# A change to a kernel

A Trainium2 kernel in raw Bass. Each change is traced through the code before it is run; then its result is given, and at the end why.

## The inputs

The reference program's inputs, by name, type and shape:

~~~text
L0_attn_x: float32 [2, 1024, 256]
L0_attn_W_kv_down: float32 [256, 64]
L0_attn_W_k_nope: float32 [64, 512]
L0_attn_W_k_rope: float32 [64, 256]
L0_attn_W_v: float32 [64, 512]
L0_attn_W_q_down: float32 [256, 192]
L0_attn_W_q_nope: float32 [192, 2048]
L0_attn_W_q_rope: float32 [192, 1024]
L0_attn_W_o: float32 [2048, 256]
L0_ffn_w1: float32 [1024, 256]
L0_ffn_b1: float32 [1024]
L0_ffn_w2: float32 [256, 1024]
L0_ffn_b2: float32 [256]
~~~

## The kernel

This version passes the check below. Parts that the changes do not touch are left out, as marked.

~~~python
from contextlib import ExitStack
import concourse.bass as bass
from concourse import mybir
P = 128
B, T, D = 2, 1024, 256
H, HKV = 16, 4
ROPE, NOPE, VD = 64, 128, 128
LAT, QR = 64, 192
INNER = 1024
LN_EPS, Q_EPS, QMAX = 1e-5, 1e-8, 127.0
SCALE = float(ROPE + NOPE) ** -0.5
MAGIC = 12582912.0
MASKED = -1e30
LOWEST = -3e38
N = B * T
NT = T // P
TT = N // P
REP = H // HKV
STEPS = B * REP
CH = 512
VC = LAT + 1
F32, F32R, F16, BF16, U32 = (mybir.dt.float32, mybir.dt.float32r, mybir.dt.float16, mybir.dt.bfloat16,
                             mybir.dt.uint32)
ALU, ACT, AX = mybir.AluOpType, mybir.ActivationFunctionType, mybir.AxisListType
def score_chunks():
    chunks = []
    for j in range(NT):
        q, left = j * P, T - j * P
        while left:
            w = left if left <= CH else (CH if left - CH >= 2 * P else left - 2 * P)
            chunks.append((j, q - P, 2 * P, P) if w == P else (j, q, w, w))
            q, left = q + w, left - w
    return chunks
KEY_BANKS = ((0, 1), (2, 5))
WVO_BANKS = (0, 1, 2, 5)
FT_BANKS = (0, 1, 2, 5, 6)
CHUNKS = score_chunks()
NC = len(CHUNKS)
ENDS = [max(c for c, x in enumerate(CHUNKS) if x[0] == j) + 1 for j in range(NT)]
SBANKS, PFRING, PRING = 3, 4, 4
assert NC % SBANKS == 0 and NC % PFRING == 0 and NT % PRING == 0
MAX_UNITS = [[(7, 0)], [(6, 0)], [(5, 0)], [(4, 0)], [(3, 0), (2, CH)], [(1, 0), (0, CH)]]
NU = len(MAX_UNITS)
USES = NU + 1
MAX_SLOT = {0: (1, 2), 1: (1, 3), 2: (1, 4), 3: (1, 5), 5: (1, 6), 6: (2, 0), 7: (2, 1)}
assert [u for _, u in sorted((m * -NT + slot, u) for slot, (m, u) in MAX_SLOT.items())] == list(range(USES))
QHI_SLOT = 4
MISC = [
# ... lines 49 to 53 left out
MISC_TURN = B * sum(len(m) for m in MISC)
MISC_BASE = 6
def misc_index(s, kind, k):
    n = sum(len(MISC[t % REP]) for t in range(s))
    return n + [x[1:] for x in MISC[s % REP]].index((kind, k))
def build(nc, x, w_kv_down, w_k_nope, w_k_rope, w_v, w_q_down, w_q_nope, w_q_rope, w_o, w1, b1, w2, b2,
          cos_rows, sin_rows, out):
    with ExitStack() as ctx:
        def sb(name, shape, dt, where=ctx):
            return where.enter_context(nc.sbuf_tensor(name, shape, dt))
        def sem(name):
            return ctx.enter_context(nc.semaphore(name))
        wq_dram = nc.dram_tensor("wq_split", [H, P, 4 * P], F32).ap()
        kr_dram = nc.dram_tensor("k_rotated", [B, HKV, ROPE, 2, T], F32).ap()
        acc = sb("acc", [P, TT, D], F32)
# ... lines 69 to 89 left out
        sm = {}
# ... lines 91 to 100 left out
        def ps(name, shape):
            return ctx.enter_context(nc.psum_tensor(name, shape, F32))
# ... lines 103 to 131 left out
        w1_sb, w2_sb = (w[:, :, :, :].bitcast(F32).rearrange("p h k m -> p (h k m)").rearrange("p (t n) -> p t n", t=t)
                        for w, t in zip(w_split, (INNER // P, D // P)))
        w1q = wqr_a[:, :, :].rearrange("p h r -> p (h r)").bitcast(BF16).rearrange("p (t d) -> p t d", d=D)
        w2q = wqr_r[:, :, :].rearrange("p h r -> p (h r)").bitcast(BF16).rearrange("p (t d) -> p t d", d=INNER)
# ... lines 136 to 172 left out
        S = {n: sem(n) for n in names}
# ... lines 174 to 183 left out
        NPART = 4
        PT = TT // NPART
        def q_of(m):
            return (m % STEPS) // REP, m % REP
        @block.sync
        def _(sp):
            def load_x(t):
                sp.dma_start(acc[:, t * PT:(t + 1) * PT, :], x_tok[:, t * PT:(t + 1) * PT, :]).then_inc(x_parts[t], 16)
            def load_wqn(g):
                c = slice(g * REP * NOPE, (g + 1) * REP * NOPE)
                sp.dma_start(wqn_a[g % 2][:, :], w_q_nope[0:P, c]).then_inc(wqn_in[g % 2], 16)
                sp.dma_start(wqn_r[g % 2][:, :], w_q_nope[P:QR, c]).then_inc(wqn_in[g % 2], 16)
# ... lines 196 to 210 left out
            for g in range(HKV):
# ... lines 212 to 215 left out
                sp.wait_ge(S["wqr_lo"], 2 * (g + 1))
                sp.wait_ge(S["wqk_hi"], 3 * (g + 1))
                sp.wait_ge(S["wqk_lo"], 3 * (g + 1))
                sp.dma_start(wq_dram[g * REP:(g + 1) * REP].rearrange("h p (k m) -> p h k m", k=4),
                             w_split[g % 2][:, :, :, :].bitcast(F32)).then_inc(wq_stored[g % 2], 16)
            sp.wait_ge(S["down_psum"], 2 * NPART)
            sp.wait_ge(S["wkr_split"], 3)
            sp.wait_ge(S["wqk_psum"], HKV)
            sp.wait_ge(wq_stored[0], 16 * 2)
            for r in range(REP):
                sp.dma_start(wq[r][:, :, :].bitcast(F32), wq_dram[r].rearrange("p (k m) -> p k m", k=4)).then_inc(wq_in[r], 16)
            sp.dma_start(w1_sb, w1.rearrange("(p t) n -> p t n", p=P)).then_inc(S["w12_in"], 16)
            sp.wait_ge(wq_stored[1], 16 * 2)
            sp.dma_start(w2_sb, w2.rearrange("(t p) n -> p t n", p=P)).then_inc(S["w12_in"], 16)
            def store_keys(n):
                gp, t = n // 4, n % 4
                b, cb = t // 2, slice(t % 2 * CH, (t % 2 + 1) * CH)
                sp.wait_ge(S["kr_hi"], n + 1)
                sp.wait_ge(S["kr_lo"], n + 1)
                sp.dma_start(kr_dram[b, 2 * gp:2 * gp + 2, :, :, cb].rearrange("g r k t -> (g r) k t"),
                             k_split[n % 2][:, :, :].bitcast(F32)).then_inc(kr_stored[n % 2], 16)
            for b in range(B):
                for n in range(2 * b, 2 * b + 2):
                    store_keys(n)
# ... lines 240 to 243 left out
            sp.wait_ge(S["xq_done"], 1)
            sp.wait_ge(S["xt_psum"], 2 * NPART)
            sp.dma_start(acc[:, :, :], x_tok).then_inc(S["acc_in"], 16)
            for n in range(4, 8):
                store_keys(n)
# ... lines 249 to 251 left out
            def row_of_maxima(n, s):
                sp.wait_ge(S["m_cast_done"], n + 1)
                for k in range(2):
                    sp.dma_start(m_row[s % 2][k:k + 1, :], m_cast[:, k, :]).then_inc(S["m_row_in"], 16)
# ... lines 256 to 288 left out
        def _(pool):
# ... lines 290 to 305 left out
            def weight_low(g):
                hs, ws = slice(g * REP, (g + 1) * REP), w_split[g % 2]
                pool.wait_ge(S["wqr_hi"], 2 * (g + 1))
                for k, w in enumerate((wqr_a, wqr_r)):
                    pool.tensor_tensor(ws[:, :, 2 * k + 1, 0:ROPE], w[:, hs, :], ws[:, :, 2 * k, 0:ROPE], ALU.subtract)\
                        .then_inc(S["wqr_lo"], 1)
            for t in range(NPART):
                c = slice(PT * t, PT * t + PT)
                pool.wait_ge(S["var_done"], t + 1)
                pool.tensor_tensor(sm["rstd"][:, c], sm["var_eps"][:, c], sm["half"], ALU.pow).then_inc(S["rstd_done"], 1)
                if t == 2:
                    weight_low(0)
            for g in range(1, HKV):
                weight_low(g)
            pool.wait_ge(S["xmax_done"], 1)
            pool.partition_all_reduce(sm["xall"], sm["xrow"], P, bass.bass_isa.ReduceOp.max).then_inc(S["xall_done"], 1)
            for n in range(4):
                pool.wait_ge(S["kr_ab"], 2 * n + 2)
                pool.tensor_tensor(kt_a[n % 2][:, :], kt_a[n % 2][:, :], kt_b[:, :], ALU.add).then_inc(S["kr_sum"], 1)
                pool.wait_ge(S["kr_hi"], n + 1)
                pool.tensor_tensor(k_split[n % 2][:, 1, :], kt_a[n % 2][:, :], k_split[n % 2][:, 0, :], ALU.subtract)\
                    .then_inc(S["kr_lo"], 1)
            pool.wait_ge(S["kr_lo"], 4)
            HR = ROPE // 2
            def rotate(n, s, used):
                raw = q_raw[s % 2]
                pool.wait_ge(S["misc_used"], used)
                pool.tensor_tensor(q_swap[0:HR, :], raw[HR:ROPE, :], sin_sb[HR:ROPE, :], ALU.mult)\
                    .then_inc(S["pool_step"], 1)
                pool.wait_ge(S["pool_step"], 4 * n - 3)
                pool.tensor_tensor(q_swap[HR:ROPE, :], raw[0:HR, :], sin_sb[0:HR, :], ALU.mult)\
                    .then_inc(S["pool_step"], 1)
                pool.wait_ge(S["pool_step"], 4 * n - 2)
                pool.tensor_tensor(raw[0:ROPE, :], raw[0:ROPE, :], cos_sb[0:ROPE, :], ALU.mult)\
                    .then_inc(S["pool_step"], 1)
                pool.wait_ge(S["pool_step"], 4 * n - 1)
                pool.tensor_tensor(raw[0:ROPE, :], raw[0:ROPE, :], q_swap[:, :], ALU.add).then_inc(S["pool_step"], 1)
                pool.wait_ge(S["pool_step"], 4 * n)
                pool.sem_inc(S["rotated"], 1)
            def query_low(n, s):
                pool.wait_ge(S["qhi_done"], n + 1)
                pool.tensor_tensor(q_lo[s % 2][:, :], q_raw[s % 2][:, :], q_hi[s % 4][:, :], ALU.subtract)\
                    .then_inc(S["qlo_done"], 1)
                pool.wait_ge(S["qlo_done"], n + 1)
            pool.wait_ge(S["rotated"], 1)
            rotate(1, 1, 4)
            query_low(0, 0)
            query_low(1, 1)
            rotate(2, 2, 6)
            pool.sem_inc(S["prep_pool"], 1)
            for s in ("prep_pe", "prep_act", "prep_dve", "prep_sp"):
                pool.wait_ge(S[s], 1)
            pool.memset(o_norm[:, :, :], 0.0).then_inc(S["fill_o"], 1)
            pool.memset(o_hi[0][:, :].bitcast(F32), 0.0).then_inc(S["fill_o"], 1)
            pool.memset(o_lo[0][:, :].bitcast(F32), 0.0).then_inc(S["fill_o"], 1)
            pool.wait_ge(S["fill_o"], 3)
            with pool.Fori(0, HKV) as g:
                for s in range(STEPS):
# ... lines 364 to 369 left out
            pool.wait_ge(S["f_hrow"], 1)
            pool.partition_all_reduce(sm["hall"], sm["hrow"], P, bass.bass_isa.ReduceOp.max).then_inc(S["f_hall"], 1)
        @block.scalar
        def _(act):
# ... lines 374 to 380 left out
            def xt(t):
                for k in range(2):
                    act.wait_ge(S["xt_psum"], 2 * t + k + 1)
                    if t >= 2:
                        act.wait_ge(S["down_psum"], 2 * (t - 1))
                    act.activation(xt_hi[t % 2][:, k, :], bank[2 * (t % 2) + k], ACT.Copy)\
                       .then_inc(S["xt_hi_done"], 1)
            def down(t):
                b, c, cb = t // 2, slice(t * CH, (t + 1) * CH), slice(t % 2 * CH, (t % 2 + 1) * CH)
                ranks, rest = bank[2 * (t % 2)], bank[2 * (t % 2) + 1]
                act.wait_ge(S["down_psum"], 2 * t + 1)
                act.activation(qc_hi[:, c], ranks, ACT.Copy).then_inc(S["down_hi"], 1)
                act.wait_ge(S["down_psum"], 2 * t + 2)
                act.activation(qc_rest[0:LAT, c], rest[0:LAT, :], ACT.Copy).then_inc(S["down_hi"], 1)
                act.activation(k_hi[b][LAT:P, cb], rest[LAT:P, :], ACT.Copy).then_inc(S["down_hi"], 1)
                act.activation(kv_f[LAT:P, c], rest[LAT:P, :], ACT.Copy).then_inc(S["down_hi"], 1)
            def weight_turned(g):
                if g:
                    act.wait_ge(S["wqk_psum"], g)
                for k in range(2):
                    act.wait_ge(S["wqt_psum"], 2 * g + k + 1)
                    act.activation(wqn_t[:, 2 * k:2 * k + 2, :],
                                   bank[4 + k][:, 0:2 * QR].rearrange("p (h q) -> p h q", q=QR), ACT.Copy)\
                       .then_inc(S["wqt_copied"], 1)
# ... lines 405 to 422 left out
            for t in range(NPART):
# ... lines 424 to 429 left out
                if t + 2 < NPART:
                    xt(t + 2)
            def keys_high(n):
                act.wait_ge(S["kr_sum"], n + 1)
                if n >= 2:
                    act.wait_ge(kr_stored[n % 2], 16 * (n // 2))
                act.activation(k_split[n % 2][:, 0, :], kt_a[n % 2][:, :], ACT.Copy).then_inc(S["kr_hi"], 1)
            def query(n, s, idx, k):
                act.wait_ge(S["misc_full"], idx + 1)
                if k == 0 and n is not None:
                    act.wait_ge(S["qlo_done"], n - 1)
                act.activation(q_raw[s % 2][:, k * CH:(k + 1) * CH], misc[:, :], ACT.Copy).then_inc(S["misc_used"], 1)
            def query_high(n, s):
                act.wait_ge(S["rotated"], n + 1)
                act.activation(q_hi[s % 4][:, :], q_raw[s % 2][:, :], ACT.Copy).then_inc(S["qhi_done"], 1)
            def both_chunks(m):
                for k in range(2):
                    query(m if m == 2 else None, m, 2 * m + k, k)
            def turned_integers(i):
                act.wait_ge(S["ft_psum"], i + 1)
                src = bank[FT_BANKS[i % len(FT_BANKS)]].bitcast(BF16)
                if i < 4:
                    dst = qx_t[:, i // 2, (i % 2) * T:(i % 2 + 1) * T]
                elif i < 6:
                    dst = w1_t[:, i - 4, :]
                else:
                    dst, src = w2_t[:, 4 * (i - 6):4 * (i - 5), :], src.rearrange("p (t n) -> p t n", n=D)
                act.activation(dst, src, ACT.Copy).then_inc(S["ft_copied"], 1)
            def weight_integers(k, w, q, name, tiles):
                act.wait_ge(S["w_scaled"], 1)
                for t in range(tiles):
                    ins = act.activation(w[:, t, :], w[:, t, :], ACT.Copy, scale=sm["rw1s" if k == 0 else "rw2s"][:, t:t + 1],
                                         bias=MAGIC)
                ins.then_inc(S["w_rounded"], 1)
                act.wait_ge(S["wqr_lo"], 2 * HKV)
                act.wait_ge(S["w_rounded"], k + 1)
                act.activation(q, w, ACT.Copy, bias=-MAGIC).then_inc(S[name], 1)
            keys_high(0)
            keys_high(1)
            both_chunks(0)
            keys_high(2)
            keys_high(3)
            both_chunks(1)
            query_high(0, 0)
            for k in range(2):
                act.wait_ge(S["kvt_psum"], k + 1)
                act.activation(kv_tok[:, 8 * k:8 * k + 8, 0:LAT], bank[5 + k].rearrange("p (t l) -> p t l", l=LAT),
                               ACT.Copy).then_inc(S["kvt_hi"], 1)
            act.wait_ge(S["x_rounded"], 1)
            act.activation(xq, acc[:, :, :], ACT.Copy, bias=-MAGIC).then_inc(S["xq_done"], 1)
            keys_high(4)
            weight_integers(0, w1_sb, w1q, "w1q_done", INNER // P)
            for n in range(5, 8):
                keys_high(n)
            query_high(1, 1)
            for k in range(4):
                act.wait_ge(S["wvo_psum"], k + 1)
                act.activation(wvo_hi[:, 2 + 2 * k:4 + 2 * k, :], bank[WVO_BANKS[k]].rearrange("p (h n) -> p h n", n=D),
                               ACT.Copy, scale=sm["kpow"]).then_inc(S["wvo_hi_done"], 1)
            both_chunks(2)
            weight_integers(1, w2_sb, w2q, "w2q_done", D // P)
            for i in range(8):
                turned_integers(i)
            act.wait_ge(S["ft_copied"], 8)
            act.sem_inc(S["prep_act"], 1)
            act.sem_inc(S["exp_done"], SBANKS)
            for s in ("prep_pe", "prep_dve", "prep_pool", "prep_sp"):
                act.wait_ge(S[s], 1)
            def turn_high(pair, k, idx):
                act.wait_ge(S["misc_full"], idx + 1)
                act.activation(o_hi[pair][:, k * CH:(k + 1) * CH], misc[:, :], ACT.Copy).then_inc(S["o_hi_done"], 1)
# ... lines 501 to 546 left out
        def _(dve):
            step = [0]
            def chained(ins):
                step[0] += 1
                ins.then_inc(S["dve_step"], 1)
                dve.wait_ge(S["dve_step"], step[0])
            mv = sm["mean_var"].rearrange("p (t k) -> p t k", k=2)
            def statistics(t):
                dve.wait_ge(x_parts[t], 16)
                for i in range(PT):
                    ins = dve.bn_stats(bnst[:, i, :], acc[:, PT * t + i, :])
                chained(ins)
                for i in range(PT):
                    ins = dve.bn_aggr(mv[:, PT * t + i, :], bnst[:, i, :])
                chained(ins)
                dve.tensor_scalar(sm["var_eps"][:, PT * t:PT * t + PT], mv[:, PT * t:PT * t + PT, 1], LN_EPS, None,
                                  ALU.add).then_inc(S["var_done"], 1)
            def layernorm(t):
                dve.wait_ge(S["rstd_done"], t + 1)
                for i in range(PT):
                    k = PT * t + i
                    ins = dve.tensor_scalar(acc[:, k, :], acc[:, k, :], mv[:, k, 0:1], sm["rstd"][:, k:k + 1],
                                            ALU.subtract, ALU.mult)
                ins.then_inc(S["xn_done"], 1)
            def swapped_key_weights():
                dve.wait_ge(S["wkr_in"], 16)
                halves = wkr[LAT:P, 0:2, :].rearrange("p k (g a r) -> p k g a r", g=HKV, a=2)
                for a in range(2):
                    ins = dve.tensor_scalar(halves[:, 1, :, a, :], halves[:, 0, :, 1 - a, :], -1.0, None, ALU.mult)
                    if a == 0:
                        chained(ins)
                ins.then_inc(S["wkr_split"], 1)
            def xt_low(t):
                for k in range(2):
                    dve.wait_ge(S["xt_hi_done"], 2 * t + k + 1)
                    dve.tensor_tensor(xt_lo[t % 2][:, k, :], bank[2 * (t % 2) + k], xt_hi[t % 2][:, k, :], ALU.subtract)\
                       .then_inc(S["xt_lo_done"], 1)
            def down_low(t):
                b, c, cb = t // 2, slice(t * CH, (t + 1) * CH), slice(t % 2 * CH, (t % 2 + 1) * CH)
                ranks, rest = bank[2 * (t % 2)], bank[2 * (t % 2) + 1]
                dve.wait_ge(S["down_hi"], 4 * t + 1)
                dve.tensor_tensor(qc_lo[:, c], ranks, qc_hi[:, c], ALU.subtract).then_inc(S["down_lo"], 1)
                dve.wait_ge(S["down_hi"], 4 * t + 4)
                dve.tensor_tensor(qc_rest[LAT:P, c], rest[0:LAT, :], qc_rest[0:LAT, c], ALU.subtract)\
                   .then_inc(S["down_lo"], 1)
                dve.tensor_tensor(k_lo[b][LAT:P, cb], rest[LAT:P, :], k_hi[b][LAT:P, cb], ALU.subtract)\
                   .then_inc(S["down_lo"], 1)
            def weight_low(g):
                ws = w_split[g % 2]
                dve.wait_ge(S["wqk_hi"], 3 * (g + 1))
                pk = bank[6].rearrange("p (k h l) -> p k h l", k=2, l=LAT)
                dve.tensor_tensor(ws[:, :, 1, ROPE:P], pk[:, 0], ws[:, :, 0, ROPE:P], ALU.subtract)\
                   .then_inc(S["wqk_lo"], 1)
                for o in (0, LAT):
                    dve.tensor_tensor(ws[o:o + LAT, :, 3, ROPE:P], pk[0:LAT, 1], ws[o:o + LAT, :, 2, ROPE:P],
                                      ALU.subtract).then_inc(S["wqk_lo"], 1)
# ... lines 603 to 607 left out
            def largest(t):
                dve.wait_ge(S["xn_done"], t + 1)
                dve.tensor_reduce(sm["xmax"][:, t:t + 1], acc[:, PT * t:PT * t + PT, :].rearrange("p t d -> p (t d)"),
                                  AX.X, ALU.max, apply_absolute_value=True).then_inc(S["xpart_done"], 1)
            layernorm(1)
            xt_low(0)
# ... lines 614 to 633 left out
            largest(3)
            dve.wait_ge(S["xpart_done"], NPART)
            dve.tensor_reduce(sm["xrow"], sm["xmax"], AX.X, ALU.max).then_inc(S["xmax_done"], 1)
            down_low(3)
            weight_low(3)
            def keys_products(n):
                cb = slice(n % 2 * CH, (n % 2 + 1) * CH)
                dve.wait_ge(S["kr_psum"], n + 1)
                if n >= 2:
                    dve.wait_ge(S["kr_lo"], n - 1)
                dve.tensor_tensor(kt_a[n % 2][:, :], bank[KEY_BANKS[n % 2][0]], cos_sb[:, cb], ALU.mult).then_inc(S["kr_ab"], 1)
                if n >= 1:
                    dve.wait_ge(S["kr_sum"], n)
                dve.tensor_tensor(kt_b[:, :], bank[KEY_BANKS[n % 2][1]], sin_sb[:, cb], ALU.mult).then_inc(S["kr_ab"], 1)
            def latent_powers():
                chained(dve.tensor_reduce(sm["kmax"][LAT:P, 0:1], kv_f[LAT:P, :], AX.X, ALU.max, apply_absolute_value=True))
                chained(dve.tensor_scalar(sm["kmax"][LAT:P, 1:2], sm["kmax"][LAT:P, 0:1], 1e-30, None, ALU.max))
                chained(dve.tensor_single_scalar(sm["kpow"][LAT:P, :].bitcast(U32), sm["kmax"][LAT:P, 1:2].bitcast(U32),
                                                 0x7F800000, ALU.bitwise_and))
                chained(dve.tensor_copy(sm["kpow"][0:LAT, :], sm["kpow"][LAT:P, :]))
                chained(dve.reciprocal(sm["rkpow"][LAT:P, :], sm["kpow"][LAT:P, :]))
                dve.tensor_scalar(kv_f[LAT:P, :], kv_f[LAT:P, :], sm["rkpow"][LAT:P, :], None, ALU.mult)\
                   .then_inc(S["kv_pow"], 1)
            mcol = sm["mcol"].rearrange("p (k i) -> p k i", k=2)
            def maxima(n, s, u):
                dve.wait_ge(S["max_done"], USES * n + (u + 1))
                dve.memset(sm["tick"], 0.0)
                for i, o in MAX_UNITS[u]:
                    w = (i + 1) * P
                    ins = dve.tensor_tensor_reduce(junk[:, o:o + w], pmax[:, o:o + w], cmask[:, T - w:T], 1.0, LOWEST,
                                                   ALU.add, ALU.max, mcol[:, s % 2, i:i + 1])
                ins.then_inc(S["max_read"], 1)
            def cast_maxima(n):
                dve.wait_ge(S["max_done"], USES * n + USES)
                dve.wait_ge(S["m_row_in"], 32 * n)
                dve.tensor_scalar(m_cast[:, 0, :], pmax[0:NT, 0:P], -1.0, None, ALU.mult).then_inc(S["m_split"], 1)
                dve.wait_ge(S["m_split"], n + 1)
                dve.scalar_tensor_tensor(out=m_cast[:, 1, :], in0=pmax[0:NT, 0:P], scalar=-1.0, in1=m_cast[:, 0, :],
                                         op0=ALU.mult, op1=ALU.subtract).then_inc(S["m_cast_done"], 1)
                dve.wait_ge(S["m_cast_done"], n + 1)
                dve.sem_inc(S["max_read"], 1)
            def pmax_use(n, s, u):
                if u < NU:
                    maxima(n, s, u)
                else:
                    cast_maxima(n)
            def normalise(n2, pv, half, odd, turned):
                hb = head[half][:, 0:4 * VC].rearrange("p (t c) -> p t c", c=VC)
                rc = sm["recip"][:, 4 * half:4 * half + 4]
                dve.wait_ge(S["pv_done"], pv)
                dve.reciprocal(rc, hb[:, :, LAT]).then_inc(S["norm_step"], 1)
                dve.wait_ge(S["norm_step"], n2)
                if turned is not None:
                    dve.wait_ge(S["misc_full"], turned)
                dve.tensor_tensor(o_norm[:, 4 * half:4 * half + 4, LAT * odd:LAT * odd + LAT], hb[:, :, 0:LAT],
                                  rc.unsqueeze(2).broadcast_to([P, 4, LAT]), ALU.mult).then_inc(S["head_read"], 1)
            def turn_low(pair, k, nth):
                dve.wait_ge(S["o_hi_done"], nth)
                c = slice(k * CH, (k + 1) * CH)
                dve.tensor_tensor(o_lo[pair][:, c], misc[:, :], o_hi[pair][:, c], ALU.subtract).then_inc(S["misc_used"], 1)
            def add_out(b, k, idx):
                dve.wait_ge(S["misc_full"], idx + 1)
                a = acc[:, NT * b + 2 * k:NT * b + 2 * k + 2, :]
                dve.tensor_tensor(a, misc[:, :].rearrange("p (t n) -> p t n", n=D), a, ALU.add).then_inc(S["misc_used"], 1)
            dve.wait_ge(S["tab_in"], 32)
            keys_products(0)
            keys_products(1)
            latent_powers()
            keys_products(2)
            keys_products(3)
            dve.wait_ge(S["xall_done"], 1)
            chained(dve.tensor_scalar(sm["sx"], sm["xall"], 1.0 / QMAX, Q_EPS, ALU.mult, ALU.max))
            chained(dve.reciprocal(sm["rsx"], sm["sx"]))
            xf = acc[:, :, :].rearrange("p t d -> p (t d)")
            dve.wait_ge(S["xt_psum"], 2 * NPART)
            dve.tensor_scalar(xf, xf, sm["rsx"], MAGIC, ALU.mult, ALU.add).then_inc(S["x_rounded"], 1)
            HR = ROPE // 2
            dve.wait_ge(S["misc_used"], 2)
            raw = q_raw[0]
            dve.tensor_tensor(q_swap[0:HR, :], raw[HR:ROPE, :], sin_sb[HR:ROPE, :], ALU.mult)
            chained(dve.tensor_tensor(q_swap[HR:ROPE, :], raw[0:HR, :], sin_sb[0:HR, :], ALU.mult))
            chained(dve.tensor_tensor(raw[0:ROPE, :], raw[0:ROPE, :], cos_sb[0:ROPE, :], ALU.mult))
            dve.tensor_tensor(raw[0:ROPE, :], raw[0:ROPE, :], q_swap[:, :], ALU.add).then_inc(S["rotated"], 1)
            for k in range(2):
                dve.wait_ge(S["kvt_hi"], k + 1)
                dve.tensor_tensor(kv_tok[:, 8 * k:8 * k + 8, VC:VC + LAT], bank[5 + k].rearrange("p (t l) -> p t l", l=LAT),
                                  kv_tok[:, 8 * k:8 * k + 8, 0:LAT], ALU.subtract).then_inc(S["kvt_lo"], 1)
            dve.wait_ge(S["w12_in"], 32)
            dve.tensor_reduce(sm["w1s"], w1_sb, AX.X, ALU.max, apply_absolute_value=True)
            chained(dve.tensor_reduce(sm["w2s"], w2_sb, AX.X, ALU.max, apply_absolute_value=True))
            for w in ("w1s", "w2s"):
                ins = dve.tensor_scalar(sm[w], sm[w], 1.0 / QMAX, Q_EPS, ALU.mult, ALU.max)
            chained(ins)
            dve.tensor_scalar(sm["s1"], sm["w1s"], sm["sx"], None, ALU.mult)
            for w in ("w1s", "w2s"):
                ins = dve.reciprocal(sm["r" + w], sm[w])
            chained(ins)
            dve.sem_inc(S["w_scaled"], 1)
            for n in range(4, 9):
                if n < 8:
                    keys_products(n)
                    dve.wait_ge(S["kr_ab"], 2 * n + 2)
                    dve.tensor_tensor(kt_a[n % 2][:, :], kt_a[n % 2][:, :], kt_b[:, :], ALU.add).then_inc(S["kr_sum"], 1)
                pmax_use(0, 0, n - 4)
                if n > 4:
                    m = n - 1
                    dve.wait_ge(S["kr_hi"], m + 1)
                    dve.tensor_tensor(k_split[m % 2][:, 1, :], kt_a[m % 2][:, :], k_split[m % 2][:, 0, :], ALU.subtract)\
                       .then_inc(S["kr_lo"], 1)
            for k in range(4):
                dve.wait_ge(S["wvo_hi_done"], k + 1)
                dve.scalar_tensor_tensor(out=wvo_lo[:, 2 + 2 * k:4 + 2 * k, :],
                                         in0=bank[WVO_BANKS[k]].rearrange("p (h n) -> p h n", n=D),
                                         scalar=sm["kpow"], in1=wvo_hi[:, 2 + 2 * k:4 + 2 * k, :],
                                         op0=ALU.mult, op1=ALU.subtract).then_inc(S["wvo_lo_done"], 1)
                pmax_use((5 + k) // USES, (5 + k) // USES, (5 + k) % USES)
            dve.wait_ge(S["acc_in"], 16)
            dve.sem_inc(S["prep_dve"], 1)
            dve.sem_inc(S["head_read"], 1)
            dve.sem_inc(S["lo_done"], PFRING)
            for s in ("prep_pe", "prep_act", "prep_pool", "prep_sp"):
                dve.wait_ge(S[s], 1)
            for i in (2, 3):
                dve.memset(p_hi[i][:, 0:2 * P], 1.0).then_inc(S["fill_p"], 1)
                dve.memset(p_lo[i][:, 0:2 * P], 0.0).then_inc(S["fill_p"], 1)
# ... lines 759 to 798 left out
            for k in range(2):
                dve.tensor_scalar(dg[:, k, :], identf[:, :], sm["w2s"][:, k:k + 1], None, ALU.mult).then_inc(S["f_dg"], 1)
            for i in range(32):
                t, c = i // 8, i % 8
# ... lines 803 to 806 left out
            dve.wait_ge(S["f_max"], 1)
            dve.tensor_reduce(sm["hrow"], sm["hmax"], AX.X, ALU.max).then_inc(S["f_hrow"], 1)
            dve.wait_ge(S["b2_in"], 32)
            for t in range(TT // 2):
                a = acc[:, 2 * t:2 * t + 2, :]
                dve.tensor_tensor(a, a, b2_row[:, :, :], ALU.add).then_inc(S["f_step"], 1)
            dve.wait_ge(S["f_hall"], 1)
            dve.tensor_scalar(sm["sh"], sm["hall"], 1.0 / QMAX, Q_EPS, ALU.mult, ALU.max).then_inc(S["f_step"], 1)
            dve.wait_ge(S["f_step"], TT // 2 + 1)
            dve.reciprocal(sm["rsh"], sm["sh"]).then_inc(S["f_step"], 1)
            dve.wait_ge(S["f_step"], TT // 2 + 2)
            dve.wait_ge(S["f_dgps"], 1)
            for k in range(2):
                dve.tensor_scalar(s2_row[:, k, :], bank[7][:, 0:D], sm["sh"], None, ALU.mult).then_inc(S["f_s2"], 1)
            for t in range(4):
                for hf in range(2):
                    h = hid[:, 4 * hf:4 * hf + 4, t * CH:(t + 1) * CH]
                    dve.tensor_scalar(h, h, sm["rsh"], MAGIC, ALU.mult, ALU.add).then_inc(S["f_round"], 1)
            def result(u):
                dve.wait_ge(S["f_out"], u + 1)
                if u >= 2:
                    dve.wait_ge(stored[u % 2], 16 * (u // 2))
                y = res[u % 2]
                dve.tensor_tensor(y[:, :, :], bank[u % 4].rearrange("p (t n) -> p t n", n=D), s2_row[:, :, :], ALU.mult)\
                   .then_inc(S["f_mul"], 1)
                dve.wait_ge(S["f_mul"], u + 1)
                dve.tensor_tensor(y[:, :, :], y[:, :, :], acc[:, 2 * u:2 * u + 2, :], ALU.add).then_inc(S["f_res"], 1)
            dve.wait_ge(S["f_s2"], 2)
            for u in range(TT // 2):
                result(u)
        @block.tensor
        def _(pe):
            def mm(dst, lhs, rhs, start, stop, last=None):
                ins = pe.matmul(dst, lhs, rhs, start=start, stop=stop, skip_group_check=True)
                if last is not None:
                    ins.then_inc(last, 1)
                return ins
            def split3(dst, lhs, rhs, last):
                n = len(lhs)
                for k in range(n):
                    (lh, ll), (rh, rl) = lhs[k], rhs[k]
                    mm(dst, lh, rh, k == 0, False)
                    mm(dst, lh, rl, False, False)
                    ins = mm(dst, ll, rh, False, k == n - 1)
                if last is not None:
                    ins.then_inc(last, 1)
            def turn_xn(t):
                pe.wait_ge(S["xn_done"], t + 1)
                if t >= 2:
                    pe.wait_ge(S["down_hi"], 4 * (t - 1))
                    pe.wait_ge(S["down_lo"], 3 * (t - 1))
                for k in range(2):
                    for i in range(PT):
                        ins = pe.transpose(bank[2 * (t % 2) + k][:, i * P:(i + 1) * P],
                                           acc[:, PT * t + i, k * P:(k + 1) * P], identf[:, :])
                    ins.then_inc(S["xt_psum"], 1)
            def down(t):
                pe.wait_ge(S["xt_lo_done"], 2 * t + 2)
                for m in range(2):
                    ms = slice(m * P, (m + 1) * P)
                    split3(bank[2 * (t % 2) + m], [(wd_hi[:, k, ms], wd_lo[:, k, ms]) for k in range(2)],
                           [(xt_hi[t % 2][:, k, :], xt_lo[t % 2][:, k, :]) for k in range(2)], S["down_psum"])
            def turn_weights(g):
                pe.wait_ge(wqn_in[g % 2], 32 * (g // 2 + 1))
                if g:
                    pe.wait_ge(S["wqt_copied"], 2 * g)
                for k in range(2):
                    o = bank[4 + k]
                    for hh in range(2):
                        cols = slice((2 * k + hh) * NOPE, (2 * k + hh + 1) * NOPE)
                        pe.transpose(o[:, hh * QR:hh * QR + P], wqn_a[g % 2][:, cols], identf[:, :])
                        ins = pe.transpose(o[:, hh * QR + P:(hh + 1) * QR], wqn_r[g % 2][:, cols],
                                           identf[0:QR - P, 0:QR - P])
                    ins.then_inc(S["wqt_psum"], 1)
            def join_weights(g):
                pe.wait_ge(S["wt_copied"], 1)
                pe.wait_ge(S["wqt_copied"], 2 * g + 2)
                if g:
                    pe.wait_ge(S["wqk_lo"], 3 * g)
                o = bank[6]
                for hh in range(REP):
                    mm(o[:, hh * LAT:(hh + 1) * LAT], wqn_t[:, hh, 0:P], wkv_t[:, g, :], True, True)
                    ins = mm(o[0:LAT, (REP + hh) * LAT:(REP + hh + 1) * LAT], wqn_t[:, hh, P:QR], wkv_t[:, g, :], True, True)
                ins.then_inc(S["wqk_psum"], 1)
# ... lines 891 to 908 left out
            def keys(n):
                gp, t = n // 4, n % 4
                b, cb = t // 2, slice(t % 2 * CH, (t % 2 + 1) * CH)
                if n < 2:
                    pe.wait_ge(S["down_lo"], 3 * (NPART - 1 + n))
                    pe.wait_ge(S["down_hi"], 4 * (NPART - 1 + n))
                else:
                    pe.wait_ge(S["kr_ab"], 2 * (n - 2) + 2)
                for k in range(2):
                    ms = slice(gp * P, (gp + 1) * P)
                    split3(bank[KEY_BANKS[n % 2][k]], [(wkr_hi[LAT:P, k, ms], wkr_lo[LAT:P, k, ms])],
                           [(k_hi[b][LAT:P, cb], k_lo[b][LAT:P, cb])], S["kr_psum"] if k else None)
            def query(b, r, k, idx):
                pe.wait_ge(S["misc_used"], idx)
                w = wq[r]
                c = slice(b * T + k * CH, b * T + (k + 1) * CH)
                mm(misc[:, :], w[:, 0, :], qc_hi[:, c], True, False)
                mm(misc[:, :], w[:, 0, :], qc_lo[:, c], False, False)
                mm(misc[:, :], w[:, 1, :], qc_hi[:, c], False, False)
                mm(misc[:, :], w[:, 2, :], qc_rest[:, c], False, False)
                mm(misc[:, :], w[:, 3, :], qc_rest[:, c], False, True, S["misc_full"])
            def first_queries(m):
                pe.wait_ge(wq_in[m], 16)
                for k in range(2):
                    query(0, m, k, 2 * m + k)
            def max_unit(n, s, u):
                b = (s % STEPS) // REP
                pe.wait_ge(S["max_read"], USES * n + u)
                for i, o in MAX_UNITS[u]:
                    w = max((i + 1) * P, 2 * P)
                    for c in range(0, w, CH):
                        cw = min(CH, w - c)
                        if w - c > CH and w - c - CH < 2 * P:
                            cw = CH
                        ins = mm(pmax[:, o + c:o + c + cw], q_hi[s % 4][:, i * P:(i + 1) * P], k_hi[b][:, c:c + cw],
                                 True, True)
                ins.then_inc(S["max_done"], 1)
            def pmax_use(n, s, u):
                if u < NU:
                    max_unit(n, s, u)
                else:
                    pe.wait_ge(S["max_read"], USES * n + NU)
                    pe.transpose(pmax[0:NT, 0:P], sm["mcol"][:, NT * (s % 2):NT * (s % 2 + 1)], identf[:, :])\
                      .then_inc(S["max_done"], 1)
# ... lines 953 to 980 left out
            def turn_pair(k, idx, read):
                pe.wait_ge(S["head_read"], read)
                pe.wait_ge(S["misc_used"], idx)
                for i in range(4):
                    ins = pe.transpose(misc[:, i * P:(i + 1) * P], o_norm[:, 4 * k + i, :], identf[:, :])
                ins.then_inc(S["misc_full"], 1)
            def out_tiles(k, entry, idx):
                pe.wait_ge(S["misc_used"], idx)
                for i in range(2):
                    ts_ = slice((2 * k + i) * P, (2 * k + i + 1) * P)
                    o = misc[:, i * D:(i + 1) * D]
                    for p in range(2):
                        hi = wvo_hi[:, bass.ds(entry + p, 1), :].rearrange("p a n -> p (a n)")
                        lo = wvo_lo[:, bass.ds(entry + p, 1), :].rearrange("p a n -> p (a n)")
                        mm(o, o_hi[p][:, ts_], hi, p == 0, False)
                        mm(o, o_hi[p][:, ts_], lo, False, False)
                        ins = mm(o, o_lo[p][:, ts_], hi, False, p == 1)
                ins.then_inc(S["misc_full"], 1)
            keys(0)
            keys(1)
            first_queries(0)
            keys(2)
            keys(3)
            first_queries(1)
            pe.wait_ge(S["kv_pow"], 1)
            pe.wait_ge(S["kr_ab"], 8)
            pe.wait_ge(S["wqk_lo"], 3 * HKV)
            for k in range(2):
                for i in range(8):
                    t = 8 * k + i
                    ins = pe.transpose(bank[5 + k][:, i * LAT:(i + 1) * LAT], kv_f[LAT:P, t * P:(t + 1) * P],
                                       identf[LAT:P, LAT:P])
                ins.then_inc(S["kvt_psum"], 1)
            for n in range(4, 8):
                if n == 5:
                    pe.wait_ge(S["kvt_lo"], 2)
                keys(n)
                if n == 4:
                    pe.wait_ge(S["qhi_done"], 1)
                    pe.wait_ge(kr_in[0], 32)
                pmax_use(0, 0, n - 4)
            pmax_use(0, 0, 4)
            pe.wait_ge(S["wo_in"], 16)
            pe.wait_ge(S["kr_ab"], 16)
            for k in range(4):
                for i in range(4):
                    h = 4 * k + i
                    row = LAT * (h % 2)
                    ins = mm(bank[WVO_BANKS[k]][row:row + LAT, (i // 2) * D:(i // 2 + 1) * D], wkv_t[:, HKV + h // REP, :],
                             wo_sb[:, h, :], True, True)
                ins.then_inc(S["wvo_psum"], 1)
                if 5 + k == USES:
                    pe.wait_ge(S["qhi_done"], 2)
                pmax_use((5 + k) // USES, (5 + k) // USES, (5 + k) % USES)
            first_queries(2)
            def turn_integers(i, tiles):
                if i >= len(FT_BANKS):
                    pe.wait_ge(S["ft_copied"], i - len(FT_BANKS) + 1)
                o = bank[FT_BANKS[i % len(FT_BANKS)]].bitcast(BF16)
                for k, tile in enumerate(tiles):
                    ins = pe.transpose(o[:, k * P:(k + 1) * P], tile, ident[:, :])
                ins.then_inc(S["ft_psum"], 1)
            pe.wait_ge(S["wvo_lo_done"], 4)
            pe.wait_ge(S["xq_done"], 1)
            for k in range(4):
                turn_integers(k, [xq[:, (k % 2) * 8 + i, (k // 2) * P:(k // 2 + 1) * P] for i in range(8)])
            pe.wait_ge(S["w1q_done"], 1)
            for k in range(2):
                turn_integers(4 + k, [w1q[:, i, k * P:(k + 1) * P] for i in range(8)])
            pe.wait_ge(S["w2q_done"], 1)
            for k in range(2):
                turn_integers(6 + k, [w2q[:, i % 2, 4 * k + i // 2::INNER // P] for i in range(8)])
# ... lines 1053 to 1130 left out
_INS = ["L0_attn_x", "L0_attn_W_kv_down", "L0_attn_W_k_nope", "L0_attn_W_k_rope", "L0_attn_W_v", "L0_attn_W_q_down",
        "L0_attn_W_q_nope", "L0_attn_W_q_rope", "L0_attn_W_o", "L0_ffn_w1", "L0_ffn_b1", "L0_ffn_w2", "L0_ffn_b2"]
def rotation_tables():
    import numpy as np
    theta = (np.float32(1.0) / np.power(np.float32(10000.0), np.arange(0, ROPE, 2, dtype=np.float32) / np.float32(ROPE))
             ).astype(np.float32)
    ang = np.outer(theta, np.arange(T, dtype=np.float32)).astype(np.float32)
    cos, sin = np.cos(ang.astype(np.float64)), np.sin(ang.astype(np.float64))
    return (np.concatenate([cos] * 4).astype(np.float32),
            np.concatenate([sin, -sin] * 2).astype(np.float32))
def kernel(**inputs):
# ... lines 1142 to 1146 left out
    for name in _INS:
        a = np.ascontiguousarray(inputs[name])
        arrays[f"in_{name}"] = a
        args.append(nc.dram_tensor(f"in_{name}", a.shape, mybir.dt.from_np(a.dtype), kind="ExternalInput").ap())
    for name, a in zip(("cos", "sin"), rotation_tables()):
        arrays[f"in_{name}"] = a
        args.append(nc.dram_tensor(f"in_{name}", a.shape, F32, kind="ExternalInput").ap())
    out = nc.dram_tensor("out_x", (B, T, D), F32, kind="ExternalOutput").ap()
# ... lines 1155 to 1158 left out
~~~

## The check

Each version is built for the chip and then run in the instruction-level simulator with its race detector on. The run must end, and the outputs must be finite and agree with the reference within bounds. A version can fail by a data race, a semaphore race, a deadlock, NaN or inf, wrong values, a read of memory that it has not written, or a refusal by the build. The simulator fills memory that was never written with NaN and refuses most reads of bytes that still belong to an earlier tile.

## Change 1, to the kernel above

~~~diff
--- before.py
+++ after.py
@@ -222,11 +222,14 @@
             sp.wait_ge(S["wkr_split"], 3)
             sp.wait_ge(S["wqk_psum"], HKV)
             sp.wait_ge(wq_stored[0], 16 * 2)
-            for r in range(REP):
+            def load_wq(r):
                 sp.dma_start(wq[r][:, :, :].bitcast(F32), wq_dram[r].rearrange("p (k m) -> p k m", k=4)).then_inc(wq_in[r], 16)
+            load_wq(0)
             sp.dma_start(w1_sb, w1.rearrange("(p t) n -> p t n", p=P)).then_inc(S["w12_in"], 16)
             sp.wait_ge(wq_stored[1], 16 * 2)
             sp.dma_start(w2_sb, w2.rearrange("(t p) n -> p t n", p=P)).then_inc(S["w12_in"], 16)
+            for r in range(1, REP):
+                load_wq(r)
             def store_keys(n):
                 gp, t = n // 4, n % 4
                 b, cb = t // 2, slice(t % 2 * CH, (t % 2 + 1) * CH)
@@ -319,13 +322,15 @@
                 weight_low(g)
             pool.wait_ge(S["xmax_done"], 1)
             pool.partition_all_reduce(sm["xall"], sm["xrow"], P, bass.bass_isa.ReduceOp.max).then_inc(S["xall_done"], 1)
-            for n in range(4):
+            def keys_sum(n):
                 pool.wait_ge(S["kr_ab"], 2 * n + 2)
                 pool.tensor_tensor(kt_a[n % 2][:, :], kt_a[n % 2][:, :], kt_b[:, :], ALU.add).then_inc(S["kr_sum"], 1)
                 pool.wait_ge(S["kr_hi"], n + 1)
                 pool.tensor_tensor(k_split[n % 2][:, 1, :], kt_a[n % 2][:, :], k_split[n % 2][:, 0, :], ALU.subtract)\
                     .then_inc(S["kr_lo"], 1)
-            pool.wait_ge(S["kr_lo"], 4)
+                pool.wait_ge(S["kr_lo"], n + 1)
+            keys_sum(0)
+            keys_sum(1)
             HR = ROPE // 2
             def rotate(n, s, used):
                 raw = q_raw[s % 2]
@@ -350,6 +355,8 @@
             pool.wait_ge(S["rotated"], 1)
             rotate(1, 1, 4)
             query_low(0, 0)
+            keys_sum(2)
+            keys_sum(3)
             query_low(1, 1)
             rotate(2, 2, 6)
             pool.sem_inc(S["prep_pool"], 1)
@@ -467,27 +474,28 @@
             keys_high(0)
             keys_high(1)
             both_chunks(0)
-            keys_high(2)
-            keys_high(3)
-            both_chunks(1)
-            query_high(0, 0)
             for k in range(2):
                 act.wait_ge(S["kvt_psum"], k + 1)
                 act.activation(kv_tok[:, 8 * k:8 * k + 8, 0:LAT], bank[5 + k].rearrange("p (t l) -> p t l", l=LAT),
                                ACT.Copy).then_inc(S["kvt_hi"], 1)
+            both_chunks(1)
+            query_high(0, 0)
+            weight_integers(0, w1_sb, w1q, "w1q_done", INNER // P)
+            keys_high(2)
+            keys_high(3)
             act.wait_ge(S["x_rounded"], 1)
             act.activation(xq, acc[:, :, :], ACT.Copy, bias=-MAGIC).then_inc(S["xq_done"], 1)
             keys_high(4)
-            weight_integers(0, w1_sb, w1q, "w1q_done", INNER // P)
-            for n in range(5, 8):
-                keys_high(n)
             query_high(1, 1)
+            keys_high(5)
+            weight_integers(1, w2_sb, w2q, "w2q_done", D // P)
+            keys_high(6)
+            keys_high(7)
             for k in range(4):
                 act.wait_ge(S["wvo_psum"], k + 1)
                 act.activation(wvo_hi[:, 2 + 2 * k:4 + 2 * k, :], bank[WVO_BANKS[k]].rearrange("p (h n) -> p h n", n=D),
                                ACT.Copy, scale=sm["kpow"]).then_inc(S["wvo_hi_done"], 1)
             both_chunks(2)
-            weight_integers(1, w2_sb, w2q, "w2q_done", D // P)
             for i in range(8):
                 turned_integers(i)
             act.wait_ge(S["ft_copied"], 8)
@@ -699,14 +707,16 @@
             keys_products(0)
             keys_products(1)
             latent_powers()
-            keys_products(2)
-            keys_products(3)
-            dve.wait_ge(S["xall_done"], 1)
-            chained(dve.tensor_scalar(sm["sx"], sm["xall"], 1.0 / QMAX, Q_EPS, ALU.mult, ALU.max))
-            chained(dve.reciprocal(sm["rsx"], sm["sx"]))
-            xf = acc[:, :, :].rearrange("p t d -> p (t d)")
-            dve.wait_ge(S["xt_psum"], 2 * NPART)
-            dve.tensor_scalar(xf, xf, sm["rsx"], MAGIC, ALU.mult, ALU.add).then_inc(S["x_rounded"], 1)
+            dve.wait_ge(S["w12_in"], 32)
+            dve.tensor_reduce(sm["w1s"], w1_sb, AX.X, ALU.max, apply_absolute_value=True)
+            chained(dve.tensor_reduce(sm["w2s"], w2_sb, AX.X, ALU.max, apply_absolute_value=True))
+            for w in ("w1s", "w2s"):
+                ins = dve.tensor_scalar(sm[w], sm[w], 1.0 / QMAX, Q_EPS, ALU.mult, ALU.max)
+            chained(ins)
+            for w in ("w1s", "w2s"):
+                ins = dve.reciprocal(sm["r" + w], sm[w])
+            chained(ins)
+            dve.sem_inc(S["w_scaled"], 1)
             HR = ROPE // 2
             dve.wait_ge(S["misc_used"], 2)
             raw = q_raw[0]
@@ -718,23 +728,20 @@
                 dve.wait_ge(S["kvt_hi"], k + 1)
                 dve.tensor_tensor(kv_tok[:, 8 * k:8 * k + 8, VC:VC + LAT], bank[5 + k].rearrange("p (t l) -> p t l", l=LAT),
                                   kv_tok[:, 8 * k:8 * k + 8, 0:LAT], ALU.subtract).then_inc(S["kvt_lo"], 1)
-            dve.wait_ge(S["w12_in"], 32)
-            dve.tensor_reduce(sm["w1s"], w1_sb, AX.X, ALU.max, apply_absolute_value=True)
-            chained(dve.tensor_reduce(sm["w2s"], w2_sb, AX.X, ALU.max, apply_absolute_value=True))
-            for w in ("w1s", "w2s"):
-                ins = dve.tensor_scalar(sm[w], sm[w], 1.0 / QMAX, Q_EPS, ALU.mult, ALU.max)
-            chained(ins)
+            dve.wait_ge(S["xall_done"], 1)
+            chained(dve.tensor_scalar(sm["sx"], sm["xall"], 1.0 / QMAX, Q_EPS, ALU.mult, ALU.max))
             dve.tensor_scalar(sm["s1"], sm["w1s"], sm["sx"], None, ALU.mult)
-            for w in ("w1s", "w2s"):
-                ins = dve.reciprocal(sm["r" + w], sm[w])
-            chained(ins)
-            dve.sem_inc(S["w_scaled"], 1)
-            for n in range(4, 9):
+            chained(dve.reciprocal(sm["rsx"], sm["sx"]))
+            xf = acc[:, :, :].rearrange("p t d -> p (t d)")
+            dve.wait_ge(S["xt_psum"], 2 * NPART)
+            dve.tensor_scalar(xf, xf, sm["rsx"], MAGIC, ALU.mult, ALU.add).then_inc(S["x_rounded"], 1)
+            for n in range(2, 9):
                 if n < 8:
                     keys_products(n)
+                if 4 <= n < 8:
                     dve.wait_ge(S["kr_ab"], 2 * n + 2)
                     dve.tensor_tensor(kt_a[n % 2][:, :], kt_a[n % 2][:, :], kt_b[:, :], ALU.add).then_inc(S["kr_sum"], 1)
-                pmax_use(0, 0, n - 4)
+                pmax_use(0, 0, n - 2)
                 if n > 4:
                     m = n - 1
                     dve.wait_ge(S["kr_hi"], m + 1)
@@ -746,7 +753,8 @@
                                          in0=bank[WVO_BANKS[k]].rearrange("p (h n) -> p h n", n=D),
                                          scalar=sm["kpow"], in1=wvo_hi[:, 2 + 2 * k:4 + 2 * k, :],
                                          op0=ALU.mult, op1=ALU.subtract).then_inc(S["wvo_lo_done"], 1)
-                pmax_use((5 + k) // USES, (5 + k) // USES, (5 + k) % USES)
+                if k < 2:
+                    pmax_use(1, 1, k)
             dve.wait_ge(S["acc_in"], 16)
             dve.sem_inc(S["prep_dve"], 1)
             dve.sem_inc(S["head_read"], 1)
@@ -999,11 +1007,8 @@
             keys(0)
             keys(1)
             first_queries(0)
-            keys(2)
-            keys(3)
-            first_queries(1)
             pe.wait_ge(S["kv_pow"], 1)
-            pe.wait_ge(S["kr_ab"], 8)
+            pe.wait_ge(S["kr_ab"], 4)
             pe.wait_ge(S["wqk_lo"], 3 * HKV)
             for k in range(2):
                 for i in range(8):
@@ -1011,15 +1016,16 @@
                     ins = pe.transpose(bank[5 + k][:, i * LAT:(i + 1) * LAT], kv_f[LAT:P, t * P:(t + 1) * P],
                                        identf[LAT:P, LAT:P])
                 ins.then_inc(S["kvt_psum"], 1)
-            for n in range(4, 8):
-                if n == 5:
+            first_queries(1)
+            for n in range(2, 9):
+                if n == 3:
                     pe.wait_ge(S["kvt_lo"], 2)
-                keys(n)
-                if n == 4:
+                if n < 8:
+                    keys(n)
+                if n == 2:
                     pe.wait_ge(S["qhi_done"], 1)
                     pe.wait_ge(kr_in[0], 32)
-                pmax_use(0, 0, n - 4)
-            pmax_use(0, 0, 4)
+                pmax_use(0, 0, n - 2)
             pe.wait_ge(S["wo_in"], 16)
             pe.wait_ge(S["kr_ab"], 16)
             for k in range(4):
@@ -1029,9 +1035,10 @@
                     ins = mm(bank[WVO_BANKS[k]][row:row + LAT, (i // 2) * D:(i // 2 + 1) * D], wkv_t[:, HKV + h // REP, :],
                              wo_sb[:, h, :], True, True)
                 ins.then_inc(S["wvo_psum"], 1)
-                if 5 + k == USES:
+                if k == 0:
                     pe.wait_ge(S["qhi_done"], 2)
-                pmax_use((5 + k) // USES, (5 + k) // USES, (5 + k) % USES)
+                if k < 2:
+                    pmax_use(1, 1, k)
             first_queries(2)
             def turn_integers(i, tiles):
                 if i >= len(FT_BANKS):
~~~

### Trace

1. Hunks in order.
 - SP: `load_wq(0)`, then w1, w2, then `load_wq(1..3)`.
 - Pool: `keys_sum(0)` and `(1)` early, `(2)` and `(3)` after `query_low(0, 0)`; each now waits on its own `kr_lo`.
 - ACT: kvt copies come before `both_chunks(1)`; w1 rounding before keys 2 and 3; `query_high(1,1)` before key 5; w2 rounding before key 6.
 - DVE: weight scales move ahead of the rotation; x scales and `x_rounded` move after the kvt lows; keys 2..7 share a loop with `pmax_use(0,0,n-2)`; the wvo loop keeps two units.
 - PE: kv transposes wait `kr_ab` 4 and precede `first_queries(1)`; keys 2..7 are joined with max units 0..6; the wvo loop keeps two units.

2. SP. Is any wq source or w2 destination unready? `wq_dram[r]` for r = 0..3 is group 0, covered by `wait_ge(wq_stored[0], 32)`, which still precedes `load_wq(0)`. w1 lands in `w_split[0]` after that same wait, and w2 in `w_split[1]` after `wq_stored[1]` 32. PE waits `wq_in[m]` 16 per tile. SP waits for nothing new here.

3. Does PE's kv transpose overwrite live PSUM? It writes banks 5 and 6. Bank 5 was filled by `keys(1)` and is read by the second product of `keys_products(1)`, the fourth `kr_ab` increment, so 4 is the exact count. Bank 6 is covered by `wqk_lo` 12. `keys(3)` is the next writer of bank 5, and `if n == 3: pe.wait_ge(S["kvt_lo"], 2)` stands before it; DVE's low follows ACT's `kvt_hi`, so both readers are done. `keys(2)` touches only banks 0 and 1, after `kr_ab` 2.

4. Where is pmax when it starts earlier? The bank table is unprinted. Its units must coexist with keys (0,1,2,5), transposes (0,1,2,5,6) and misc, which leaves two of 3, 4, 7 for it. Bank 3's last earlier readers are the `down` copies and the `down_low` subtracts; `keys(1)` waits `down_lo` 12 and `down_hi` 16. Bank 4 was read by `weight_turned`, waited on in `join_weights` through `wqt_copied`. These waits still come first on PE.

5. First deadlock chain. DVE: products 0 and 1, powers, `w12_in` 32, `w_scaled`, `misc_used` 2, rotation.
 - ACT gives `misc_used` 2 after keys 0 and 1 high, which need Pool sums 0 and 1, which need `kr_ab` 2 and 4. These are met.
 - PE then emits `kvt_psum`, and ACT copies it; DVE's `kvt_hi` waits are met.
 - PE `first_queries(1)` needs `misc_used` 2 and 3; ACT reads in `both_chunks(1)`, giving 3 and 4.
 - `query_high(0,0)` needs `rotated` 1, which DVE has issued. Pool `rotate(1,1,4)` has `misc_used` 4, then `query_low(0,0)` has `qhi_done` 1.

6. First joined trip, n=2. PE `keys(2)` gives `kr_psum` 3; then it waits `qhi_done` 1 and `kr_in[0]` 32. DVE product 2 waits `kr_lo` 1 and `kr_sum` 2, both from Pool's early pair, then `max_done` 1. Could `kr_in[0]` depend on DVE product 3? The loads are in left-out lines after the store loop's body. The printed nesting, `for b` with stores `2b, 2b+1`, fits a load per batch, so batch 0 needs only stores 0 and 1, whose `kr_lo` 2 is available. Nothing printed shows all four stores coming first; this stays a residual risk.

7. Trips n=3 and 4. Product 3 waits `kr_lo` 2 and `kr_sum` 3. Pool's sum 2 has `kr_ab` 6 from trip 2, so `kr_sum` becomes 3. ACT key 2 high follows w1 rounding, whose waits `w_scaled` and `wqr_lo` 8 are already satisfiable, and `kr_stored[0]` 16. Pool then subtracts to `kr_lo` 3. Trip 4: product 4 needs `kr_lo` 3 and `kr_sum` 4; Pool's sum 3 has `kr_ab` 8. DVE then adds sum 4, giving `kr_sum` 5. PE `keys(4)` needs `kr_ab` 6, `keys(5)` 8: met.

8. Do Pool and DVE increments of `kr_lo` or `kr_sum` mix? DVE's fifth `kr_sum` follows its wait for 4. DVE's fifth `kr_lo` comes at n=5, m=4, after `keys_products(5)` waited `kr_lo` 4. Each level has one possible producer. Pool's final wait for 4 can only be met by its own increment, since DVE requires 4 first.

9. Last trips. n=5, m=4 needs `kr_hi` 5: ACT key 4 follows `x_rounded`, issued before DVE's loop, and `kr_stored[0]` 32 from store 2, which precedes SP's `xq_done` wait. n=6, m=5 needs ACT key 5, behind `query_high(1,1)`; Pool's `rotated` 2 came before its keys 2 and 3, so there is no cycle. n=7, m=6 needs key 6, behind w2 rounding, ready, and `kr_stored[0]` 48 from store 4 (`kr_lo` 5 reached at n=5). n=8: PE's u=6 transpose waits `max_read` 6, from DVE u=5 at n=7; the cast makes `max_read` 7; m=7 finishes with `kr_hi` 8.

10. Do unit counts agree? Before: five units, then units 5, 6, (1,0), (1,1). Now seven, then (1,0), (1,1): nine on both engines. `max_unit(1,1,0)` waits `max_read` 7, DVE waits `max_done` 8; then 8 and 9. `q_hi[1]` is covered by `qhi_done` 2, waited at k=0. ACT reaches wvo after key 7, and DVE reaches its wvo loop after `kr_lo` 8; no cycle.

11. DVE scalars. w1s and w2s: reductions, chain, scale, chain, reciprocals, chain, then `w_scaled`. `sx` is chained before `s1` and `rsx` read it; `rsx` is chained before the x rounding. `s1` was before `w_scaled` and now is after; only the weight reciprocals are read by `weight_integers`. `acc` is rounded after `xt_psum` 8 and after `largest` on the same engine; SP reloads it after `xq_done`.

12. Shared buffers. `q_swap`: DVE uses it before `rotated` 1, Pool after. `q_raw[0]`: `both_chunks(2)` waits `qlo_done` 1, after `query_low(0,0)`. `kt_b`: each second product waits for the previous `kr_sum`. `w2q` overwrites `wqr_r` earlier, but still behind `wqr_lo` 8. Where `kv_tok`, `junk`, `xq` and `cmask` live is in left-out lines, so aliases with them cannot be tested.

13. Weighing. Every printed wait resolves and no race shows. The riskiest new access is PE's early write of banks 5 and 6, closed by `pe.wait_ge(S["kr_ab"], 4)` with `wqk_lo` 12, and its successor by `kvt_lo` 2 at n=3. The remaining doubts are the hidden `kr_in[0]` load position and hidden aliases. The forecast is a pass.

Verdict before the run: it passes the check (chance of passing: 80 in 100).

### Result

The version passed the check.

## Why change 1 passed

A near version deadlocked:

~~~text
DeadlockException: Deadlock detected!
simulate(): machine quiescent with 45 timeline(s) still parked — deadlock:
  core 0 I-115: parked on SemWait { wait: SyncWait { sync_type: semaphore, id: 137, ant_name: Some("kr_hi"), wait_mode: sem_ge_imm, wait_value: Some(3), wait_reg: None }, receive_overhead_ns: 0 }
  core 0 I-2083: parked on SemWait { wait: SyncWait { sync_type: semaphore, id: 136, ant_name: Some("kr_sum"), wait_mode: sem_ge_imm, wait_value: Some(3), wait_reg: None }, receive_overhead_ns: 7 }
[cut]
~~~

From that version to this one:

~~~diff
--- before.py
+++ after.py
@@ -356,7 +356,7 @@
             rotate(1, 1, 4)
             query_low(0, 0)
-            query_low(1, 1)
             keys_sum(2)
             keys_sum(3)
+            query_low(1, 1)
             rotate(2, 2, 6)
             pool.sem_inc(S["prep_pool"], 1)
~~~

The tight place is the crossing of Pool and ACT. ACT issues `keys_high(2)` and `keys_high(3)` before `query_high(1, 1)`, as it did before the change, and the first of them waits for `kr_sum` 3. What moved is Pool's pair of sums 2 and 3, which now stands among the query steps. Only Pool's `keys_sum(2)` gives that value. Pool's `query_low(1, 1)` begins with `pool.wait_ge(S["qhi_done"], n + 1)`, a wait for 2, which only ACT's `query_high(1, 1)` can meet.

The passing version prints `keys_sum(2)` and `keys_sum(3)` before `query_low(1, 1)`, so Pool gives `kr_sum` 3 and 4 first. ACT passes both key copies, then `x_rounded` and `keys_high(4)`, whose `kr_sum` 5 comes from DVE, and reaches `query_high(1, 1)`. Its `rotated` 2 is already there from `rotate(1, 1, 4)`.

The near version had `query_low(1, 1)` first. Pool then waits for ACT, and ACT for Pool. The printed part of the message fits this: it has a wait for `kr_sum` 3 (I-2083) and one for `kr_hi` 3 (I-115). The first is likely ACT in `keys_high(2)` or DVE in `keys_products(3)`, which wait for the same value. The second is likely SP in `store_keys(2)`. Pool's own wait, for `qhi_done` 2, is not in the printed part; it follows from the code.

The deciding rule comes from the code: each engine runs its waits in program order, and these two orders must not cross.

On a chip. No chip run of this version is shown, and a pass in the simulator leaves that open.

The trace in hindsight. The forecast was right. Steps 7 and 9 carry it: sum 2 has `kr_ab` 6, key 2 gets `kr_sum` 3, and `rotated` 2 precedes Pool's keys 2 and 3. Neither says that `query_low(1, 1)`, with its wait for `qhi_done` 2, must stand after `keys_sum(2)` and `keys_sum(3)`, the order on which the near version failed. Step 13 names banks 5 and 6 as the riskiest access instead. Step 4 inferred the pmax banks from an unprinted table, step 6 guessed where the `kr_in[0]` load sits, and step 12 left aliases open. The pass settles these for the simulator only.

To carry over. When work is reordered on two engines that hand results both ways, list each engine's waits in program order and check that no wait stands ahead of an increment which the other engine needs before it can meet that wait. Here that means Pool's `qhi_done` 2 against ACT's `kr_sum` 3.
